# A change to a kernel

A Trainium2 kernel in raw Bass. Each change is traced through the code before it is run; then its result is given, and at the end why.

## The inputs

From the reference program:

~~~python
kernel_name = 'mk_seq_postln_d1_jaxref_r8_52e850'
~~~

The reference program's inputs, by name, type and shape:

~~~text
L0_attn_hidden: float32 [2, 1024, 128]
L0_attn_norm1_w: float32 [128]
L0_attn_norm2_w: float32 [128]
L0_attn_g_wq: float32 [128, 128]
L0_attn_g_kv_down: float32 [128, 32]
L0_attn_g_k_up: float32 [32, 32]
L0_attn_g_v_up: float32 [32, 32]
L0_attn_g_wo: float32 [128, 128]
L0_attn_l_wq: float32 [128, 128]
L0_attn_l_wk: float32 [128, 32]
L0_attn_l_wv: float32 [128, 32]
L0_attn_l_wo: float32 [128, 128]
L0_ffn_W1: float32 [512, 128]
L0_ffn_b1: float32 [512]
L0_ffn_W2: float32 [128, 512]
L0_ffn_b2: float32 [128]
~~~

## The kernel

This version passes the check below. Parts that the changes do not touch are left out, as marked.

~~~python
from contextlib import ExitStack
import numpy as np
import concourse.bass as bass
from concourse import mybir
BATCH, SEQ, D = 2, 1024, 128
HEADS, KV_HEADS, HD, LATENT, WIN = 16, 4, 8, 32, 32
GROUP = HEADS // KV_HEADS
FF = 4 * D
P = 128
TILES = BATCH * SEQ // P
KT = SEQ // P
CT = 4
CHUNK = CT * P
CHUNKS = TILES // CT
UNITS = BATCH * KV_HEADS
QW, KVW = HEADS * HD, KV_HEADS * HD
QKW = QW + KVW
QKH = HEADS + KV_HEADS
PARTS = 3
ROWS3 = PARTS * HD
STACK = PARTS * ROWS3
BANK = 512
SCALE = float(1.0 / np.sqrt(np.float32(HD)))
BASES = (1000000.0, 10000.0)
EPS_RMS, EPS_LN, EPS_Q = 1e-6, 1e-5, 1e-5
MASKED = -1e30
def score_fills():
    fills = []
    for qc in range(SEQ // CHUNK):
        lo = qc * CHUNK
        first = lo // P
        for kt in range(first + 1):
            fills += [[(h, kt, lo, CHUNK)] for h in range(GROUP)]
        fills += [[(h, first + 1, lo + P, CHUNK - P), (h, first + 3, lo + 3 * P, P)] for h in range(GROUP)]
        fills += [[(h, first + 2, lo + 2 * P, 2 * P), (h + 1, first + 2, lo + 2 * P, 2 * P)]
                  for h in range(0, GROUP, 2)]
    return fills
FILLS = score_fills()
PER_STEP = 3
STEPS = len(FILLS) // PER_STEP
FILLS_QC0 = 10
assert len(FILLS) == STEPS * PER_STEP
RING = 4
def value_groups():
    groups, found = {}, {}
    for f, fill in enumerate(FILLS):
        at = 0
        for h, kt, q0, w in fill:
            found.setdefault((f >= FILLS_QC0, kt), []).append((h, kt, q0, w, f, at))
            at += w
    for (qc, kt), pieces in found.items():
        step = min(max(p[4] for p in pieces) // PER_STEP + 1, STEPS - 1)
        groups.setdefault(step, []).append((int(qc), pieces))
    return groups
GROUPS = value_groups()
# ... lines 56 to 59 left out
        for _, pieces in groups:
# ... lines 61 to 70 left out
FREED = slots_freed()
# ... lines 72 to 75 left out
        for _, kt, q0, w in FILLS[PER_STEP * step + n]:
# ... lines 77 to 84 left out
MASKED_STEPS = [s for s in range(STEPS) if diagonal_runs(s)]
LOCAL_STEPS = 2
NEWTON = 3 + 3 * 3
ADDS = {
# ... lines 89 to 98 left out
    def __init__(self, kind, chain=None, **more):
        self.kind, self.chain, self.counts = kind, chain, {}
        self.step = more.get("step")
        self.unit = more.get("unit")
        self.qc = more.get("qc")
        self.bank = more.get("bank", chain.bank if chain else None)
        if chain:
            chain.items[kind] = self
class Chain:
    def __init__(self, what, bank, batch, half, copies):
        self.what, self.bank, self.batch, self.copies = what, bank, batch, copies
        self.half = half
        self.items = {}
def count_up(plan, so_far, times):
    per, seen = {}, {}
    for item in plan:
        for key, n in ADDS.get(item.kind, {}).items():
            per[item.bank, key] = per.get((item.bank, key), 0) + n
    for item in plan:
        for key, n in ADDS.get(item.kind, {}).items():
            at = (item.bank, key)
            seen[at] = seen.get(at, 0) + n
            item.counts[key] = (so_far.get(at, 0), per[at] if times > 1 else 0, seen[at])
    for at, n in per.items():
        so_far[at] = so_far.get(at, 0) + times * n
def place(stages, chain):
    return [(at, Item(kind, chain)) for at, kind in stages]
def merged(*placed):
    return [item for _, item in sorted((x for p in placed for x in p), key=lambda x: x[0])]
def make_plans():
# ... lines 129 to 132 left out
    last = ["O", "W", "Z", "X", "H0", "H1", "H2", "H3", "Y"]
    def staggered(kinds, chain, first, apart=1.0):
        return place([(first + apart * n, k) for n, k in enumerate(kinds)], chain)
# ... lines 136 to 138 left out
    def global_body(chain, stages):
        steps = [(float(n), Item("att", step=n % STEPS, unit=n // STEPS)) for n in range(2 * STEPS)]
        done = [(u * STEPS + s, u, qc) for u in range(2) for qc, s in enumerate((LAST_QC0, STEPS - 1))]
        outs = [(at + 0.1, Item("evac", unit=u, qc=qc)) for at, u, qc in done]
        toks = [(min(at + 2, 2 * STEPS - 1) + 0.2, Item("tok", unit=u, qc=qc, bank=7)) for at, u, qc in done]
        return merged(steps, outs, toks, place(stages, chain))
    chain = Chain("global", 7, 1, None, "dve")
# ... lines 146 to 148 left out
    chain = Chain("local", 7, 0, None, "dve")
# ... lines 150 to 152 left out
    count_up(plans["B"], so_far, 2)
    def local_steps(first, places):
        return [(at, Item("local", step=first + n)) for n, at in enumerate(places)]
    chains = [Chain("local", 6 + n, 1, n, "act") for n in range(2)]
# ... lines 157 to 168 left out
PLANS = make_plans()
def build(nc, hidden, norm1_w, norm2_w, g_wq, g_kv_down, g_k_up, g_v_up, g_wo,
          l_wq, l_wk, l_wv, l_wo, w1, b1, w2, b2, rope_tab, out):
    F32, BF16, I32 = mybir.dt.float32, mybir.dt.bfloat16, mybir.dt.int32
    ACT, ALU, AX = mybir.ActivationFunctionType, mybir.AluOpType, mybir.AxisListType
    PHASE = {"global": 0, "local": 1}
    ctx = ExitStack()
    with ctx:
        def sb(name, shape, dt=F32):
            return ctx.enter_context(nc.sbuf_tensor(name, shape, dt))
        def sem(name):
            return ctx.enter_context(nc.semaphore(name))
        def per_bank(make):
            return {bank: make(bank) for bank in (6, 7)}
        q_rows = nc.dram_tensor("q_rows", (2, UNITS, ROWS3, GROUP, SEQ), BF16, kind="Internal").ap()
        k_rows = nc.dram_tensor("k_rows", (2, UNITS, ROWS3, SEQ), BF16, kind="Internal").ap()
# ... lines 185 to 188 left out
        v_prev = sb("v_prev", [P, TILES, KVW])
        q_parts = sb("q_parts", [GROUP * ROWS3, UNITS, SEQ], BF16)
        k_parts = sb("k_parts", [KV_HEADS * ROWS3, BATCH, SEQ], BF16)
        ident = sb("ident", [P, P])
        ident_bf = sb("ident_bf", [P, P], BF16)
        ones = sb("ones", [P, P])
        band = sb("band", [P, 2, 2, GROUP * WIN], BF16)
        rope = sb("rope", [P, KT, 2, 2 * HD])
        norm_w = [sb("norm_w_global", [P, 1]), sb("norm_w_local", [P, 1])]
        wq_g = sb("wq_g", [P, QW])
        wdown = sb("wdown", [P, LATENT])
        wup = sb("wup", [LATENT, 2 * KVW])
        wqkv_l = sb("wqkv_l", [P, QKW + KVW])
# ... lines 202 to 216 left out
        square = sb("square", [P, CT, QKW])
        rot_b = sb("rot_b", [P, CT // 2, QKW])
        rest = sb("rest", [P, CT, QKW])
        sums, inverse = sb("sums", [P, CT * QKH]), sb("inverse", [P, CT * QKH])
        newton_v, newton_t = sb("newton_v", [P, CT * QKH]), sb("newton_t", [P, CT * QKH])
        stats, moments = sb("stats", [P, CT, 6]), sb("moments", [P, CT, 2])
        qs = [sb(f"qs{i}", [STACK, GROUP, SEQ], BF16) for i in range(2)]
        ks = [sb(f"ks{i}", [STACK, WIN + SEQ], BF16) for i in range(2)]
        wide = sb("wide", [P, RING * PER_STEP, BANK])
        probs = [wide[:, PER_STEP * i:PER_STEP * (i + 1), :] for i in range(RING)]
        probs_l = [wide[:, 2 * i:2 * (i + 1), :] for i in range(2)]
        h_t = {6: wide[:, 4:8, :], 7: wide[:, 8:12, :]}
        vs = [sb(f"vs{i}", [P, KT, 32]) for i in range(2)]
        v_diag = [[sb(f"v_{n}{i}", [P, KT, P]) for i in range(2)] for n in ("own", "before")]
        acc_t = [sb(f"acc_t{i}", [P, BANK]) for i in range(2)]
        sums_inv = sb("sums_inv", [P, CT * GROUP])
        ps = ctx.enter_context(nc.psum_tensor("ps", [P, 8, BANK], F32))
        ACC = 6
# ... lines 235 to 237 left out
        consts = sem("consts")
# ... lines 239 to 241 left out
        read = per_bank(lambda n: sem(f"read{n}"))
# ... lines 243 to 252 left out
        v_ready_g = sem("v_ready_g")
        scored_l, exped_l, weighted_l = sem("scored_l"), sem("exped_l"), sem("weighted_l")
        acc_read_l, out_l = sem("acc_read_l"), sem("out_l")
        inv_l = sem("inv_l")
        v_ready_l = sem("v_ready_l")
        parts_out = [[sem(f"parts_out_{ph}{b}") for b in range(BATCH)] for ph in ("global", "local")]
        stack_in = [sem(f"stack_in{u}") for u in range(2)]
        v_shifted = [sem(f"v_shifted{b}") for b in range(BATCH)]
        stored = sem("stored")
        block = ctx.enter_context(nc.Block())
        LOOPS = {"A": (0, 0), "B": (KV_HEADS, 1)}
        def value(counts, it=0):
            before, per, within = counts
            return it * per + (before + within) if per else before + within
        def tiles(chain, it, first=0, n=CT):
            at = chain.batch * KT + first
            if chain.half is None:
                return bass.ds(it * CT + at, n)
            return slice(at + chain.half * CT, at + chain.half * CT + n)
        def tokens(chain, it):
            return bass.ds(it * CHUNK, CHUNK) if chain.half is None else slice(chain.half * CHUNK, (chain.half + 1) * CHUNK)
        def bank_bf(bank):
            return ps[:, bank, :].bitcast(BF16)
        STACK_DMAS = 1 + PARTS
        OUT_DMAS = 1 + KV_HEADS
        @block.sync
        def _(sp):
            src = hidden.rearrange("b (t p) d -> p (b t) d", p=P)
            def load_x(c):
                sp.dma_start(x0[:, c * CT:(c + 1) * CT, :], src[:, c * CT:(c + 1) * CT, :]).then_inc(x_in[c], 16)
            load_x(0)
            sp.dma_start(norm_w[0][:, :], norm1_w.rearrange("(p a) -> p a", a=1)).then_inc(prep_in, 16)
            sp.dma_start(wdown[:, :], g_kv_down).then_inc(prep_in, 16)
            sp.dma_start(wup[:, 0:KVW], g_k_up).then_inc(prep_in, 16)
            sp.dma_start(wup[:, KVW:2 * KVW], g_v_up).then_inc(prep_in, 16)
            sp.dma_start(wq_g[:, :], g_wq).then_inc(prep_in, 16)
            sp.dma_start(rope[:, :, :, :], rope_tab.rearrange("(t p) h c -> p t h c", p=P)).then_inc(prep_in, 16)
            for c in range(1, CHUNKS):
                load_x(c)
            for dst, s in ((norm_w[1][:, :], norm2_w.rearrange("(p a) -> p a", a=1)),
                           (wo[0][:, :], g_wo), (wo[1][:, :], l_wo), (wqkv_l[:, 0:QW], l_wq),
                           (wqkv_l[:, QW:QKW], l_wk), (wqkv_l[:, QKW:QKW + KVW], l_wv),
                           (b2b[:, :], b2.partition_broadcast(P)),
                           (w1n[:, :, :], w1.rearrange("(a p) d -> p a d", p=P)), (w2n[:, :], w2)):
                sp.dma_start(dst, s).then_inc(rest_in, 16)
            sp.dma_start(b1c[:, :], b1.rearrange("(a p) -> p a", p=P), allow_slow_non_contiguous=True)\
                .then_inc(rest_in, 16)
            def store_parts(chain, it=0):
                out_sem = parts_out[PHASE[chain.what]][chain.batch]
                q_out, k_out = q_rows[PHASE[chain.what]], k_rows[PHASE[chain.what]]
                half = it if chain.half is None else chain.half
                tok = slice(half * CHUNK, (half + 1) * CHUNK)
                unit = chain.batch * KV_HEADS
                sp.wait_ge(read[chain.bank], value(chain.items["K"].counts["use"], it))
                sp.dma_start(k_out[unit:unit + KV_HEADS, :, tok].rearrange("u r n -> (u r) n"),
                             k_parts[:, chain.batch, tok]).then_inc(out_sem, 16)
                for g in range(KV_HEADS):
                    if g % 2 == 0:
                        sp.wait_ge(read[chain.bank], value(chain.items[f"Q{g // 2}"].counts["use"], it))
                    sp.dma_start(q_out[unit + g, :, :, tok].rearrange("r h n -> h r n"),
                                 q_parts[:, unit + g, tok]).then_inc(out_sem, 16)
            def load_stacks(phase, unit):
                u, batch = unit % 2, unit // KV_HEADS
                sp.wait_ge(parts_out[phase][batch], 2 * OUT_DMAS * 16)
                sp.wait_ge(stack_free, phase * UNITS + unit + 1)
                for j in range(PARTS):
                    sp.dma_start(ks[u][j * ROWS3:(j + 1) * ROWS3, WIN:WIN + SEQ],
                                 k_rows[phase, unit, j * HD:(j + 1) * HD, :].unsqueeze(0).broadcast_to([PARTS, HD, SEQ]))\
                        .then_inc(stack_in[u], 16)
                sp.dma_start(qs[u][:, :, :].rearrange("p h n -> p (h n)"),
                             q_rows[phase, unit].rearrange("r h n -> r (h n)").unsqueeze(0)
                             .broadcast_to([PARTS, ROWS3, GROUP * SEQ])).then_inc(stack_in[u], 16)
            def shift_v(b, chains, times):
                for chain in chains:
                    sp.wait_ge(read[chain.bank], value(chain.items["P1"].counts["use"], times - 1))
                ts = slice(b * KT, (b + 1) * KT)
                sp.dma_start(v_prev[WIN:P, ts, :], v_all[0:P - WIN, ts, :]).then_inc(v_shifted[b], 16)
                sp.dma_start(v_prev[0:WIN, b * KT + 1:(b + 1) * KT, :],
                             v_all[P - WIN:P, b * KT:(b + 1) * KT - 1, :]).then_inc(v_shifted[b], 16)
            def chains_of(name):
                return sorted({i.chain for i in PLANS[name] if i.chain}, key=lambda c: c.half or 0)
            def load_all(phase, units):
                for unit in units:
                    load_stacks(phase, unit)
            sp.wait_ge(consts, 1)
            for chain in chains_of("start"):
                store_parts(chain)
            load_all(0, [0, 1, 2])
            store_parts(chains_of("A")[0], 0)
            load_all(0, [3])
            store_parts(chains_of("A")[0], 1)
            load_all(0, [4, 5, 6])
            store_parts(chains_of("B")[0], 0)
            load_all(0, [7])
            store_parts(chains_of("B")[0], 1)
            shift_v(0, chains_of("B"), 2)
            load_all(1, [0, 1, 2, 3])
            for chain in chains_of("C"):
                store_parts(chain)
            shift_v(1, chains_of("C"), 1)
            load_all(1, [4, 5, 6, 7])
            dst = out.rearrange("b (t p) d -> p (b t) d", p=P)
            n = 0
            for name in ("D", "end"):
                for chain in chains_of(name):
                    sp.wait_ge(result[chain.bank], value(chain.items["Y"].counts["y"]))
                    sp.dma_start(dst[:, tiles(chain, 0), :], x1[:, tiles(chain, 0), :]).then_inc(stored, 16)
                    n += 16
            sp.wait_ge(stored, n)
        @block.gpsimd
        def _(pool):
            chained = [0]
            def link(ins):
                chained[0] += 1
                ins.then_inc(pool_c, 1)
                pool.wait_ge(pool_c, chained[0])
            nc.gpsimd.memset(ones[:, :], 1.0)
            nc.gpsimd.memset(ident[:, :], 0.0)
            link(nc.gpsimd.memset(ident_bf[:, :], 0.0))
            for m in (ident, ident_bf):
                last = nc.gpsimd.affine_select(out=m[:, :], in_=m[:, :], compare_op=ALU.not_equal, fill=1.0,
                                               base=0, pattern=[[-1, P]], channel_multiplier=1)
            for i in range(2):
                last = nc.gpsimd.memset(ks[i][:, 0:WIN], 0.0)
                last = nc.gpsimd.memset(vs[i][:, :, :], 1.0)
            last.then_inc(consts, 1)
            def local_constants():
                for i in range(2):
                    for n in range(2):
                        nc.gpsimd.memset(v_diag[n][i][:, :, :], 0.0)
                nc.gpsimd.memset(v_prev[:, :, :], 0.0)
                link(nc.gpsimd.memset(band[:, :, :, :], 0.0))
                for j in range(P // WIN):
                    rows = slice(j * WIN, (j + 1) * WIN)
                    half = band[rows, :, 0, :].rearrange("p t (h q) -> p t h q", h=GROUP)
                    nc.gpsimd.affine_select(out=half, in_=half, compare_op=ALU.is_ge, fill=MASKED, base=0,
                                            pattern=[[0, 2], [0, GROUP], [1, WIN]], channel_multiplier=-1)
                    half = band[rows, :, 1, :].rearrange("p t (h q) -> p t h q", h=GROUP)
                    nc.gpsimd.affine_select(out=half, in_=half, compare_op=ALU.is_gt, fill=MASKED, base=0,
                                            pattern=[[0, 2], [0, GROUP], [-1, WIN]], channel_multiplier=1)
                    for i in range(2):
                        for n in range(2):
                            first = 1 if (n, j) == (1, 0) else 0
                            last = nc.gpsimd.memset(v_diag[n][i][rows, first:, j * WIN + HD:(j + 1) * WIN], 1.0)
                last.then_inc(consts, 1)
                pool.wait_ge(consts, 2)
            def current_outputs(item, it):
                nc.gpsimd.tensor_copy(o_cur[:, :, :], heads_out[:, tiles(item.chain, it), :]).then_inc(o_ready, 1)
            def mask(unit, s):
                pool.wait_ge(exped_g, unit * STEPS + s + 1)
                pool.sem_inc(pool_go, 1)
                for first, n, cols in diagonal_runs(s):
                    for at in cols:
                        blk = probs[s % RING][:, first:first + n, at:at + P]
                        last = nc.gpsimd.affine_select(out=blk, in_=blk, compare_op=ALU.is_ge, fill=0.0, base=0,
                                                       pattern=[[0, n], [1, P]], channel_multiplier=-1)
                last.then_inc(masked_g, 1)
            local_constants()
            for name, (before, batch) in LOOPS.items():
                if name == "B":
                    pool.wait_ge(read[7], value(PLANS["A"][-1].counts["use"], 1))
                with pool.Fori(0, 2) as it:
                    for item in PLANS[name]:
                        if item.kind == "att":
                            unit = it * 2 + (before + item.unit)
                            if item.step == 0:
                                pool.wait_ge(evac_g, unit * 2 + 1)
                                src = v_all[:, batch * KT:(batch + 1) * KT, bass.ds((it * 2 + item.unit) * HD, HD)]
                                nc.gpsimd.tensor_copy(vs[item.unit][:, :, 0:HD], src).then_inc(v_ready_g, 1)
                            if item.step in MASKED_STEPS:
                                mask(unit, item.step)
                        elif item.kind == "ocur":
                            current_outputs(item, it)
            def build_v_diag(unit):
                b, g = unit // KV_HEADS, unit % KV_HEADS
                if unit >= 2:
                    pool.wait_ge(weighted_l, LOCAL_STEPS * (unit - 1))
                if g == 0:
                    pool.wait_ge(v_shifted[b], 32)
                for n, v in ((0, v_all), (1, v_prev)):
                    for j in range(P // WIN):
                        rows = slice(j * WIN, (j + 1) * WIN)
                        last = nc.gpsimd.tensor_copy(v_diag[n][unit % 2][rows, :, j * WIN:j * WIN + HD],
                                                     v[rows, b * KT:(b + 1) * KT, g * HD:(g + 1) * HD])
                last.then_inc(v_ready_l, 1)
                pool.wait_ge(v_ready_l, unit + 1)
            pool.wait_ge(masked_g, UNITS * len(MASKED_STEPS))
            for name in ("C", "D"):
                for item in PLANS[name]:
# ... lines 442 to 448 left out
        def _(act):
            def copy(item, dst, src, **more):
                n = item.bank
                act.wait_ge(filled[n], value(item.counts["use"]))
                nc.scalar.activation(dst, src, more.pop("func", ACT.Copy), **more).then_inc(read[n], 1)
            def side(item):
                c = item.chain
                if c is None or c.copies != "act":
                    return
                n, kind = c.bank, item.kind
                if kind == "O":
                    copy(item, o_t[n][:, :], ps[:, n, :])
                elif kind == "X" and c.what == "tail":
                    copy(item, xn_t[n][:, :], ps[:, n, :])
                elif kind == "X":
                    copy(item, xn_t[n][:, :], ps[:, n, :], scale=norm_w[PHASE[c.what]][:, :])
                elif kind == "L":
                    copy(item, lat_t[n][:, :], ps[0:LATENT, n, :])
                elif kind in ("Q0", "Q1"):
                    g = c.batch * KV_HEADS + 2 * int(kind[1])
                    copy(item, q_parts[:, g:g + 2, tokens(c, 0)],
                         bank_bf(n)[0:GROUP * ROWS3, :].rearrange("p (g n) -> p g n", g=2))
                elif kind in ("H0", "H1", "H2", "H3"):
                    f = int(kind[1])
                    copy(item, h_t[n][:, f, :], ps[:, n, :], func=ACT.Relu, bias=b1c[:, f:f + 1])
            act.wait_ge(prep_in, 6 * 16)
            for item in PLANS["start"]:
                side(item)
            for name, (before, _) in LOOPS.items():
                with act.Fori(0, 2) as it:
                    for item in PLANS[name]:
                        if item.kind == "att":
                            step = (it * 2 + (before + item.unit)) * STEPS + item.step
                            act.wait_ge(scored_g, step + 1)
                            act.wait_ge(p_free_g, step + 1)
                            slot = (item.step % 2) * PER_STEP
                            nc.scalar.activation(probs[item.step % RING][:, :, :], ps[:, slot:slot + PER_STEP, :],
                                                 ACT.Exp, scale=SCALE).then_inc(exped_g, 1)
            act.wait_ge(rest_in, 10 * 16)
            act.wait_ge(parts_out[0][1], 2 * OUT_DMAS * 16)
            for name in ("C", "D", "end"):
                for item in PLANS[name]:
                    if item.kind == "local":
                        s = item.step % LOCAL_STEPS
                        act.wait_ge(scored_l, item.step + 1)
                        if item.step >= 2:
                            act.wait_ge(weighted_l, item.step - 1)
                        nc.scalar.activation(probs_l[s][:, :, :], ps[:, 2 * s:2 * s + 2, :], ACT.Exp, scale=SCALE)\
                            .then_inc(exped_l, 1)
                    else:
                        side(item)
        @block.vector
        def _(dve):
            def linker(item, it):
                sem_, total = dve_link[item.bank], ADDS[item.kind]["link"]
                start, n = value(item.counts["link"], it) - total, [0]
                def link(ins):
                    n[0] += 1
                    ins.then_inc(sem_, 1)
                    dve.wait_ge(sem_, start + n[0])
                def done():
                    assert n[0] == total, (item.kind, n[0])
                return link, done
            def inverse_root(link, y, total, scale, eps):
                n = y.shape[1]
                v, t = newton_v[:, 0:n], newton_t[:, 0:n]
                link(nc.vector.tensor_scalar(v, total, scale, eps, ALU.mult, ALU.add))
                link(nc.vector.tensor_scalar(t.bitcast(I32), v.bitcast(I32), 1, None, ALU.logical_shift_right))
                link(nc.vector.tensor_scalar(y.bitcast(I32), t.bitcast(I32), -1.0, float(0x5F3759DF), ALU.mult, ALU.add))
                for _ in range(3):
                    link(nc.vector.tensor_tensor(t, y, y, ALU.mult))
                    link(nc.vector.scalar_tensor_tensor(out=t, in0=t, scalar=-0.5, in1=v, op0=ALU.mult, op1=ALU.mult))
                    link(nc.vector.scalar_tensor_tensor(out=y, in0=t, scalar=1.5, in1=y, op0=ALU.add, op1=ALU.mult))
            def of_heads(x):
                return x.rearrange("p t (h d) -> p (t h) d", d=HD)
            def wide_bank(n):
                return ps[:, n, :].rearrange("p (t d) -> p t d", d=D)
            def filled_by_pe(item, it):
                dve.wait_ge(filled[item.bank], value(item.counts["use"], it))
            def copy(item, it, dst, src):
                filled_by_pe(item, it)
                nc.vector.tensor_copy(dst, src).then_inc(read[item.bank], 1)
# ... lines 531 to 640 left out
            def normalised(o, dst, link):
                inv = sums_inv[:, :].rearrange("p (t h) -> p t h", h=GROUP)
                link(nc.vector.reciprocal(inv, o[:, :, :, HD]))
                return nc.vector.tensor_tensor(dst.rearrange("p t (h d) -> p t h d", d=HD), o[:, :, :, 0:HD],
                                               inv.unsqueeze(3).broadcast_to([P, CT, GROUP, HD]), ALU.mult)
# ... lines 646 to 703 left out
                        def link(ins):
                            ins.then_inc(inv_l, 1)
                            dve.wait_ge(inv_l, item.step + 1)
# ... lines 707 to 718 left out
        def _(pe):
            def bank_free(item, it):
                before = value(item.counts["use"], it) - 1
                if not isinstance(before, int) or before > 0:
                    pe.wait_ge(read[item.bank], before)
            def transposes(bank, src):
                for t in range(CT):
                    ins = nc.tensor.transpose(ps[:, bank, t * P:(t + 1) * P], src(t), ident[:, :])
                return ins
            def side(item, it=0):
# ... lines 729 to 732 left out
                if kind == "O":
                    if c.half is None:
                        pe.wait_ge(o_ready, value(c.items["ocur"].counts["ocur"], it))
                        ins = transposes(n, lambda t: o_cur[:, t, :])
                    else:
                        if c.what == "tail":
                            pe.wait_ge(out_l, (c.batch + 1) * KV_HEADS * LOCAL_STEPS)
                        ins = transposes(n, lambda t: heads_out[:, tiles(c, 0, t, 1), :].rearrange("p a d -> p (a d)"))
                elif kind == "W":
# ... lines 742 to 744 left out
                elif kind == "X":
                    pe.wait_ge(xs_ready[n], value(c.items["Z" if c.what == "tail" else "F"].counts["xs"], it))
                    ins = transposes(n, lambda t: xs[n][:, t, :])
                elif kind == "L":
# ... lines 749 to 758 left out
                elif kind in ("K", "Q0", "Q1"):
                    if kind == "K":
                        pe.wait_ge(parts_ready[n], value(c.items["N2"].counts["parts"], it))
                    for g, first in enumerate([HEADS] if kind == "K" else [2 * int(kind[1]) * GROUP, (2 * int(kind[1]) + 1) * GROUP]):
                        for t in range(CT):
# ... lines 764 to 774 left out
                elif kind == "gamma":
                    pe.wait_ge(w_sums, 1)
                    ins = nc.tensor.matmul(ps[:, n, 0:2], ones[:, :], wsum[:, :], start=True, stop=True)
                elif kind == "wt1":
                    pe.wait_ge(w_ternary, 1)
                    ins = transposes(n, lambda t: w1n[:, t, :])
                elif kind == "wt2":
                    ins = transposes(n, lambda t: w2n[:, t * P:(t + 1) * P])
                elif kind == "tok":
                    pe.wait_ge(evac_g, item.out_unit * 2 + (item.qc + 4))
                    ins = transposes(n, lambda t: acc_t[item.qc][:, t * P:(t + 1) * P])
                ins.then_inc(filled[n], 1)
            def scores(u, s, pairs):
                if s == 0:
                    pe.wait_ge(stack_in[u], pairs * (16 * STACK_DMAS))
                for n in range(PER_STEP):
                    at = 0
                    for h, kt, q0, w in FILLS[PER_STEP * s + n]:
                        ins = nc.tensor.matmul(ps[:, (s % 2) * PER_STEP + n, at:at + w],
                                               ks[u][:, WIN + kt * P:WIN + (kt + 1) * P], qs[u][:, h, q0:q0 + w],
                                               start=True, stop=True)
                        at += w
                ins.then_inc(scored_g, 1)
            def weighted(u, s, unit):
                for n, (qc, pieces) in enumerate(GROUPS.get(s, [])):
                    if n == 0:
                        if s == min(GROUPS):
                            pe.wait_ge(v_ready_g, unit + 1)
                    last = max(fill for _, _, _, _, fill, _ in pieces) // PER_STEP
                    if last == s:
                        pe.wait_ge(exped_g, unit * STEPS + s + 1)
                    masked = sum(m <= last for m in MASKED_STEPS)
                    if masked:
                        pe.wait_ge(masked_g, unit * len(MASKED_STEPS) + masked)
                    kt = pieces[0][1]
                    if kt == 0:
                        pe.wait_ge(evac_g, unit * 2 + (qc + 3))
                    for h, kt, q0, w, fill, at in pieces:
                        to = q0 - qc * CHUNK
# ... lines 814 to 818 left out
                if FREED[s]:
                    ins.then_inc(p_free_g, FREED[s])
            pe.wait_ge(consts, 1)
            pe.wait_ge(prep_in, 6 * 16)
            pe.sem_inc(stack_free, 2)
            pe.sem_inc(p_free_g, RING)
# ... lines 825 to 828 left out
            for name, (before, _) in LOOPS.items():
                if name == "B":
                    pe.wait_ge(rest_in, 10 * 16)
                with pe.Fori(0, 2) as it:
                    for item in PLANS[name]:
                        if item.kind == "att":
                            u, s = item.unit, item.step
                            unit = it * 2 + (before + u)
                            pairs = it + (before // 2 + 1)
                            pe.wait_ge(exped_g, unit * STEPS + s + 1)
                            if s + 2 < STEPS:
                                scores(u, s + 2, pairs)
# ... lines 841 to 852 left out
            def local_scores(step):
                unit, s = divmod(step, LOCAL_STEPS)
                u = unit % 2
                if step >= 2:
                    pe.wait_ge(exped_l, step - 1)
                if s == 0:
                    pe.wait_ge(stack_in[u], (UNITS // 2 + unit // 2 + 1) * 16 * STACK_DMAS)
                for n in range(2):
                    bank = 2 * s + n
                    nc.tensor.matmul(ps[:, bank, :], ident_bf[:, :], band[:, :, :, :].rearrange("p a b c -> p (a b c)"),
                                     start=True, stop=False, skip_group_check=True)
                    for k2 in range(2):
                        for half in range(2):
                            for j in range(P // WIN):
                                c = (CT * s + 2 * n + k2) * P + j * WIN
                                first = WIN + c if half == 0 else c
                                col = (k2 * 2 + half) * P
                                ins = nc.tensor.matmul(ps[WIN * j:WIN * (j + 1), bank, col:col + P],
                                                       ks[u][:, first:first + WIN], qs[u][:, :, c:c + WIN],
                                                       start=False, stop=(k2 == 1 and half == 1), skip_group_check=True)
                ins.then_inc(scored_l, 1)
            def local_weighted(step):
                unit, s = divmod(step, LOCAL_STEPS)
                pe.wait_ge(exped_l, step + 1)
                if step >= 2:
                    pe.wait_ge(acc_read_l, step - 1)
                if s == 0:
                    pe.wait_ge(v_ready_l, unit + 1)
                for t in range(CT):
                    for half in range(2):
                        ins = nc.tensor.matmul(ps[:, 4 + s, t * P:(t + 1) * P], v_diag[half][unit % 2][:, s * CT + t, :],
                                               probs_l[s][:, t // 2, ((t % 2) * 2 + half) * P:((t % 2) * 2 + half + 1) * P],
                                               start=half == 0, stop=half == 1)
                        if s == 1 and t == half == 0:
                            ins.then_inc(stack_free, 1)
                ins.then_inc(weighted_l, 1)
            pe.wait_ge(consts, 2)
            pe.wait_ge(read[7], value(PLANS["B"][-1].counts["use"], 1))
            for name in ("C", "D", "end"):
                steps = [item.step for item in PLANS[name] if item.kind == "local"]
# ... lines 893 to 902 left out
_INS = ["L0_attn_hidden", "L0_attn_norm1_w", "L0_attn_norm2_w", "L0_attn_g_wq", "L0_attn_g_kv_down",
        "L0_attn_g_k_up", "L0_attn_g_v_up", "L0_attn_g_wo", "L0_attn_l_wq", "L0_attn_l_wk", "L0_attn_l_wv",
        "L0_attn_l_wo", "L0_ffn_W1", "L0_ffn_b1", "L0_ffn_W2", "L0_ffn_b2"]
def rope_table():
    tab = np.zeros((SEQ, 2, 2 * HD), np.float32)
    for n, base in enumerate(BASES):
        inv = np.float32(1.0) / np.float32(base) ** (np.arange(0, HD, 2, dtype=np.float32) / np.float32(HD))
        angle = np.arange(SEQ, dtype=np.float32)[:, None] * inv[None, :].astype(np.float32)
        tab[:, n, 0:HD] = np.repeat(np.cos(angle), 2, axis=1)
        tab[:, n, HD:HD + HD // 2] = -np.sin(angle)
        tab[:, n, HD + HD // 2:] = np.sin(angle)
    return tab
def kernel(**inputs):
# ... lines 916 to 921 left out
    for name in _INS:
        a = _np.ascontiguousarray(inputs[name])
        arrays[f"in_{name}"] = a
        args.append(nc.dram_tensor(f"in_{name}", a.shape, _mybir.dt.from_np(a.dtype), kind="ExternalInput").ap())
    tab = rope_table()
    arrays["in_rope"] = tab
    args.append(nc.dram_tensor("in_rope", tab.shape, _mybir.dt.from_np(tab.dtype), kind="ExternalInput").ap())
    out = nc.dram_tensor("out_0", (BATCH, SEQ, D), _mybir.dt.float32, kind="ExternalOutput").ap()
# ... lines 930 to 933 left out
~~~

## The check

Each version is built for the chip and then run in the instruction-level simulator with its race detector on. The run must end, and the outputs must be finite and agree with the reference within bounds. A version can fail by a data race, a semaphore race, a deadlock, NaN or inf, wrong values, a read of memory that it has not written, or a refusal by the build. The simulator fills memory that was never written with NaN and refuses most reads of bytes that still belong to an earlier tile.

## Change 1, to the kernel above

~~~diff
--- before.py
+++ after.py
@@ -192,7 +192,6 @@
         ident = sb("ident", [P, P])
         ident_bf = sb("ident_bf", [P, P], BF16)
         ones = sb("ones", [P, P])
-        band = sb("band", [P, 2, 2, GROUP * WIN], BF16)
         rope = sb("rope", [P, KT, 2, 2 * HD])
         norm_w = [sb("norm_w_global", [P, 1]), sb("norm_w_local", [P, 1])]
         wq_g = sb("wq_g", [P, QW])
@@ -220,8 +219,9 @@
         sums, inverse = sb("sums", [P, CT * QKH]), sb("inverse", [P, CT * QKH])
         newton_v, newton_t = sb("newton_v", [P, CT * QKH]), sb("newton_t", [P, CT * QKH])
         stats, moments = sb("stats", [P, CT, 6]), sb("moments", [P, CT, 2])
-        qs = [sb(f"qs{i}", [STACK, GROUP, SEQ], BF16) for i in range(2)]
-        ks = [sb(f"ks{i}", [STACK, WIN + SEQ], BF16) for i in range(2)]
+        qs = [sb(f"qs{i}", [P, GROUP, SEQ], BF16) for i in range(2)]
+        ks = [sb(f"ks{i}", [P, WIN + SEQ], BF16) for i in range(2)]
+        kb = [sb(f"kb{i}", [P, WIN + SEQ], BF16) for i in range(2)]
         wide = sb("wide", [P, RING * PER_STEP, BANK])
         probs = [wide[:, PER_STEP * i:PER_STEP * (i + 1), :] for i in range(RING)]
         probs_l = [wide[:, 2 * i:2 * (i + 1), :] for i in range(2)]
@@ -273,7 +273,8 @@
             return bass.ds(it * CHUNK, CHUNK) if chain.half is None else slice(chain.half * CHUNK, (chain.half + 1) * CHUNK)
         def bank_bf(bank):
             return ps[:, bank, :].bitcast(BF16)
-        STACK_DMAS = 1 + PARTS
+        HALF_DMAS = 2 * PARTS
+        LOCAL_DMAS = 1 + 2 * PARTS
         OUT_DMAS = 1 + KV_HEADS
         @block.sync
         def _(sp):
@@ -297,31 +298,42 @@
                 sp.dma_start(dst, s).then_inc(rest_in, 16)
             sp.dma_start(b1c[:, :], b1.rearrange("(a p) -> p a", p=P), allow_slow_non_contiguous=True)\
                 .then_inc(rest_in, 16)
-            def store_parts(chain, it=0):
-                out_sem = parts_out[PHASE[chain.what]][chain.batch]
-                q_out, k_out = q_rows[PHASE[chain.what]], k_rows[PHASE[chain.what]]
+            stores = {(phase, b): 0 for phase in range(2) for b in range(BATCH)}
+            def store(chain, stage, it=0):
+                phase, b = PHASE[chain.what], chain.batch
                 half = it if chain.half is None else chain.half
                 tok = slice(half * CHUNK, (half + 1) * CHUNK)
-                unit = chain.batch * KV_HEADS
-                sp.wait_ge(read[chain.bank], value(chain.items["K"].counts["use"], it))
-                sp.dma_start(k_out[unit:unit + KV_HEADS, :, tok].rearrange("u r n -> (u r) n"),
-                             k_parts[:, chain.batch, tok]).then_inc(out_sem, 16)
-                for g in range(KV_HEADS):
-                    if g % 2 == 0:
-                        sp.wait_ge(read[chain.bank], value(chain.items[f"Q{g // 2}"].counts["use"], it))
-                    sp.dma_start(q_out[unit + g, :, :, tok].rearrange("r h n -> h r n"),
-                                 q_parts[:, unit + g, tok]).then_inc(out_sem, 16)
-            def load_stacks(phase, unit):
+                unit = b * KV_HEADS
+                sp.wait_ge(read[chain.bank], value(chain.items[stage].counts["use"], it))
+                if stage == "K":
+                    sp.dma_start(k_rows[phase, unit:unit + KV_HEADS, :, tok].rearrange("u r n -> (u r) n"),
+                                 k_parts[:, b, tok]).then_inc(parts_out[phase][b], 16)
+                    stores[phase, b] += 1
+                else:
+                    for g in range(unit + 2 * int(stage[1]), unit + 2 * int(stage[1]) + 2):
+                        sp.dma_start(q_rows[phase, g, :, :, tok].rearrange("r h n -> h r n"), q_parts[:, g, tok])\
+                            .then_inc(parts_out[phase][b], 16)
+                        stores[phase, b] += 1
+            def store_all(chain, it=0):
+                for stage in ("K", "Q0", "Q1"):
+                    store(chain, stage, it)
+            def load_stacks(phase, unit, first=0, n=SEQ):
                 u, batch = unit % 2, unit // KV_HEADS
-                sp.wait_ge(parts_out[phase][batch], 2 * OUT_DMAS * 16)
+                sp.wait_ge(parts_out[phase][batch], stores[phase, batch] * 16)
                 sp.wait_ge(stack_free, phase * UNITS + unit + 1)
-                for j in range(PARTS):
-                    sp.dma_start(ks[u][j * ROWS3:(j + 1) * ROWS3, WIN:WIN + SEQ],
-                                 k_rows[phase, unit, j * HD:(j + 1) * HD, :].unsqueeze(0).broadcast_to([PARTS, HD, SEQ]))\
-                        .then_inc(stack_in[u], 16)
-                sp.dma_start(qs[u][:, :, :].rearrange("p h n -> p (h n)"),
-                             q_rows[phase, unit].rearrange("r h n -> r (h n)").unsqueeze(0)
-                             .broadcast_to([PARTS, ROWS3, GROUP * SEQ])).then_inc(stack_in[u], 16)
+                for dst in (ks, kb)[:phase + 1]:
+                    for j in range(PARTS):
+                        sp.dma_start(dst[u][j * ROWS3:(j + 1) * ROWS3, WIN + first:WIN + first + n],
+                                     k_rows[phase, unit, j * HD:(j + 1) * HD, first:first + n].unsqueeze(0)
+                                     .broadcast_to([PARTS, HD, n])).then_inc(stack_in[u], 16)
+                if n == SEQ:
+                    sp.dma_start(qs[u][0:STACK, :, :].rearrange("p h n -> p (h n)"),
+                                 q_rows[phase, unit].rearrange("r h n -> r (h n)").unsqueeze(0)
+                                 .broadcast_to([PARTS, ROWS3, GROUP * SEQ])).then_inc(stack_in[u], 16)
+                else:
+                    for j in range(PARTS):
+                        sp.dma_start(qs[u][j * ROWS3:(j + 1) * ROWS3, :, first:first + n],
+                                     q_rows[phase, unit, :, :, first:first + n]).then_inc(stack_in[u], 16)
             def shift_v(b, chains, times):
                 for chain in chains:
                     sp.wait_ge(read[chain.bank], value(chain.items["P1"].counts["use"], times - 1))
@@ -331,26 +343,38 @@
                              v_all[P - WIN:P, b * KT:(b + 1) * KT - 1, :]).then_inc(v_shifted[b], 16)
             def chains_of(name):
                 return sorted({i.chain for i in PLANS[name] if i.chain}, key=lambda c: c.half or 0)
-            def load_all(phase, units):
+            def load_global(*units):
                 for unit in units:
-                    load_stacks(phase, unit)
-            sp.wait_ge(consts, 1)
-            for chain in chains_of("start"):
-                store_parts(chain)
-            load_all(0, [0, 1, 2])
-            store_parts(chains_of("A")[0], 0)
-            load_all(0, [3])
-            store_parts(chains_of("A")[0], 1)
-            load_all(0, [4, 5, 6])
-            store_parts(chains_of("B")[0], 0)
-            load_all(0, [7])
-            store_parts(chains_of("B")[0], 1)
+                    for first in (0, CHUNK):
+                        load_stacks(0, unit, first, CHUNK)
+            def load_local(*units):
+                for unit in units:
+                    load_stacks(1, unit)
+            sp.wait_ge(consts, 2)
+            c0, c1 = chains_of("start")
+            store(c0, "K")
+            store(c0, "Q0")
+            load_stacks(0, 0, 0, CHUNK)
+            store(c1, "K")
+            store(c1, "Q0")
+            load_stacks(0, 0, CHUNK, CHUNK)
+            load_global(1)
+            store(c0, "Q1")
+            store(c1, "Q1")
+            load_global(2)
+            store_all(chains_of("A")[0], 0)
+            load_global(3)
+            store_all(chains_of("A")[0], 1)
+            load_global(4, 5, 6)
+            store_all(chains_of("B")[0], 0)
+            load_global(7)
+            store_all(chains_of("B")[0], 1)
             shift_v(0, chains_of("B"), 2)
-            load_all(1, [0, 1, 2, 3])
+            load_local(0, 1, 2, 3)
             for chain in chains_of("C"):
-                store_parts(chain)
+                store_all(chain)
             shift_v(1, chains_of("C"), 1)
-            load_all(1, [4, 5, 6, 7])
+            load_local(4, 5, 6, 7)
             dst = out.rearrange("b (t p) d -> p (b t) d", p=P)
             n = 0
             for name in ("D", "end"):
@@ -373,23 +397,32 @@
                 last = nc.gpsimd.affine_select(out=m[:, :], in_=m[:, :], compare_op=ALU.not_equal, fill=1.0,
                                                base=0, pattern=[[-1, P]], channel_multiplier=1)
             for i in range(2):
-                last = nc.gpsimd.memset(ks[i][:, 0:WIN], 0.0)
-                last = nc.gpsimd.memset(vs[i][:, :, :], 1.0)
+                nc.gpsimd.memset(vs[i][:, :, :], 1.0)
+                nc.gpsimd.memset(ks[i][:, :], 0.0)
+                ins = nc.gpsimd.memset(kb[i][:, :], 0.0)
+            link(ins)
+            for i in range(2):
+                last = nc.gpsimd.memset(qs[i][2 * WIN:P, :, :], 0.0)
             last.then_inc(consts, 1)
+            pool.wait_ge(consts, 1)
             def local_constants():
                 for i in range(2):
                     for n in range(2):
                         nc.gpsimd.memset(v_diag[n][i][:, :, :], 0.0)
-                nc.gpsimd.memset(v_prev[:, :, :], 0.0)
-                link(nc.gpsimd.memset(band[:, :, :, :], 0.0))
+                link(nc.gpsimd.memset(v_prev[:, :, :], 0.0))
+                rows = slice(P - WIN, P)
+                for i in range(2):
+                    place = qs[i][rows, :, :].rearrange("p h (b q) -> p (h b) q", q=WIN)
+                    nc.gpsimd.affine_select(out=place, in_=place, compare_op=ALU.not_equal, fill=1.0, base=0,
+                                            pattern=[[0, GROUP * SEQ // WIN], [1, WIN]], channel_multiplier=-1)
+                    own = ks[i][rows, :].rearrange("p (b k) -> p b k", k=WIN)
+                    nc.gpsimd.affine_select(out=own, in_=own, compare_op=ALU.is_ge, fill=MASKED, base=0,
+                                            pattern=[[0, 1 + SEQ // WIN], [-1, WIN]], channel_multiplier=1)
+                    old = kb[i][rows, :].rearrange("p (b k) -> p b k", k=WIN)
+                    nc.gpsimd.affine_select(out=old, in_=old, compare_op=ALU.is_gt, fill=MASKED, base=0,
+                                            pattern=[[0, 1 + SEQ // WIN], [1, WIN]], channel_multiplier=-1)
                 for j in range(P // WIN):
                     rows = slice(j * WIN, (j + 1) * WIN)
-                    half = band[rows, :, 0, :].rearrange("p t (h q) -> p t h q", h=GROUP)
-                    nc.gpsimd.affine_select(out=half, in_=half, compare_op=ALU.is_ge, fill=MASKED, base=0,
-                                            pattern=[[0, 2], [0, GROUP], [1, WIN]], channel_multiplier=-1)
-                    half = band[rows, :, 1, :].rearrange("p t (h q) -> p t h q", h=GROUP)
-                    nc.gpsimd.affine_select(out=half, in_=half, compare_op=ALU.is_gt, fill=MASKED, base=0,
-                                            pattern=[[0, 2], [0, GROUP], [-1, WIN]], channel_multiplier=1)
                     for i in range(2):
                         for n in range(2):
                             first = 1 if (n, j) == (1, 0) else 0
@@ -786,12 +819,14 @@
                 ins.then_inc(filled[n], 1)
             def scores(u, s, pairs):
                 if s == 0:
-                    pe.wait_ge(stack_in[u], pairs * (16 * STACK_DMAS))
+                    pe.wait_ge(stack_in[u], pairs * (32 * HALF_DMAS) - 16 * HALF_DMAS)
+                elif s == FILLS_QC0 // PER_STEP:
+                    pe.wait_ge(stack_in[u], pairs * (32 * HALF_DMAS))
                 for n in range(PER_STEP):
                     at = 0
                     for h, kt, q0, w in FILLS[PER_STEP * s + n]:
                         ins = nc.tensor.matmul(ps[:, (s % 2) * PER_STEP + n, at:at + w],
-                                               ks[u][:, WIN + kt * P:WIN + (kt + 1) * P], qs[u][:, h, q0:q0 + w],
+                                               ks[u][0:STACK, WIN + kt * P:WIN + (kt + 1) * P], qs[u][0:STACK, h, q0:q0 + w],
                                                start=True, stop=True)
                         at += w
                 ins.then_inc(scored_g, 1)
@@ -856,20 +891,18 @@
                 if step >= 2:
                     pe.wait_ge(exped_l, step - 1)
                 if s == 0:
-                    pe.wait_ge(stack_in[u], (UNITS // 2 + unit // 2 + 1) * 16 * STACK_DMAS)
+                    pe.wait_ge(stack_in[u], UNITS // 2 * 32 * HALF_DMAS + (unit // 2 + 1) * 16 * LOCAL_DMAS)
                 for n in range(2):
                     bank = 2 * s + n
-                    nc.tensor.matmul(ps[:, bank, :], ident_bf[:, :], band[:, :, :, :].rearrange("p a b c -> p (a b c)"),
-                                     start=True, stop=False, skip_group_check=True)
                     for k2 in range(2):
-                        for half in range(2):
+                        for half, keys in enumerate((ks, kb)):
                             for j in range(P // WIN):
                                 c = (CT * s + 2 * n + k2) * P + j * WIN
                                 first = WIN + c if half == 0 else c
                                 col = (k2 * 2 + half) * P
                                 ins = nc.tensor.matmul(ps[WIN * j:WIN * (j + 1), bank, col:col + P],
-                                                       ks[u][:, first:first + WIN], qs[u][:, :, c:c + WIN],
-                                                       start=False, stop=(k2 == 1 and half == 1), skip_group_check=True)
+                                                       keys[u][:, first:first + WIN], qs[u][:, :, c:c + WIN],
+                                                       start=True, stop=True)
                 ins.then_inc(scored_l, 1)
             def local_weighted(step):
                 unit, s = divmod(step, LOCAL_STEPS)
~~~

### Trace

1. The diff, hunk by hunk.
- `band` is removed.
- `qs`, `ks` grow from 72 to 128 partitions, and `kb` (2 × [128, 1056] bf16) is new.
- `STACK_DMAS` becomes `HALF_DMAS` = 6 and `LOCAL_DMAS` = 7.
- SP: `store` works per stage and counts in `stores`. `load_stacks` takes a column range and also fills `kb` in phase 1. The order of stores and loads changes, and SP waits for `consts` 2.
- Pool: zeroes `ks`, `kb` and `qs[64:128]`, then writes mask patterns into rows 96..127.
- PE global: slices `0:STACK`, with two waits on `stack_in[u]` per unit.
- PE local: the band matmul goes, 128 rows are contracted, half 1 reads `kb`, and every matmul has `start=True, stop=True`.

2. Space and legality. A tensor's bytes are reserved on all partitions, so 72 to 128 rows costs nothing. `kb` costs 2 × 1056 × 2 = 4224 bytes and `band` returns 1024, a net 3200 bytes per partition. No total can be formed from the print. The new Pool memsets and selects touch only SBUF, at start partitions 0, 64 and 96. `(h b)` merges evenly: row stride 1024 = 32 blocks of 32.

3. Do the masks hold the same function? The removed band code uses `base=0` for each 32-row slice, so the channel index counts from the slice start.
- `place` writes 1.0 where q == r, over zeros.
- `own` keeps 0 where r − k >= 0 and otherwise puts −1e30. The product at output row k, query q is `ks[96+q, k]`, masked for k > q. The old band kept q − k >= 0, so this is the same.
- `old` keeps k − r > 0; the old band kept k − q > 0, also the same.
- Blocks start at multiples of 32 for both `WIN + c` and `c`. At c = 0, half 1 reads `kb` columns 0..31: zeros in the data rows, pattern in rows 96..127.

The mask arithmetic is right.

4. Is every contracted row written? Rows 0..71 come from DMA. Rows 72..95 are zero in `ks`, `kb` (full memset) and `qs` (memset from 64). Rows 96..127 are patterned. `qs` rows 64..71 get both a memset and a DMA, but SP has `sp.wait_ge(consts, 2)` before any load. DMAs never touch rows 96..127, so the patterns survive the global phase. No NaN enters here.

5. Pool order. `link(ins)` follows the `ks`/`kb` memsets. The `qs` memsets end in `last.then_inc(consts, 1)` and `pool.wait_ge(consts, 1)`, before the selects. The `v_diag` zeroing is followed by `link(...v_prev...)` before the 1.0 memsets. The waits separate each rewrite from its predecessor. Pool waits on nothing from SP here, so `consts` 2 arrives without a cycle.

6. PSUM in `local_scores`. Four 128-column blocks in four quadrants of one bank are each written once with `start=True, stop=True`. The Trainium skill's PSUM page says such a start clears bits over the bank × quadrant, but not data. No later matmul accumulates onto those blocks, so the earlier ones keep their values. The removed matmul carried no wait; `exped_l` and `stack_in` remain.

7. Stores at SP. c0 K and Q0 give 1 + 2 = 3 stores, so the first load waits `parts_out` 48. After c1 K and Q0 the wait is 96. After both Q1 it is 160 = 2·5·16, which matches ACT's unchanged `2 * OUT_DMAS * 16`. Each wait covers everything SP has issued so far on that semaphore, so no later store can supply its count. Q0 stores units 0 and 1, exactly what is loaded before Q1; unit 2 comes after.

8. Totals of `stack_in[u]`. A global half is 3 `ks` + 3 `qs` = 6 DMAs = 96. A unit is 192, and `pairs * (32 * HALF_DMAS)` gives 192, 384, 576, 768. A local unit is 3 + 3 + 1 = 7 DMAs, so the first local wait is 768 + 112 = 880. Totals agree, so no hang follows from counts.

9. Which fills need the second half? qc 0 has 4 + 4 + 2 = 10 fills, with keys and queries below column 512. Steps 0..2 use fills 0..8. Step 3 uses 9..11 and waits at `FILLS_QC0 // PER_STEP` = 3. The split is placed correctly.

10. Can the half wait be met by the wrong increments? Unit 1, u = 1, pairs = 1: at s = 0 PE waits `stack_in[1] >= 192 - 96` = 96. SP runs `load_global(1)`: six DMAs for columns 0..511, then six for 512..1023, all `.then_inc(stack_in[u], 16)`. Between the halves SP executes only `parts_out >= 96`, already met, and `stack_free >= 2`, already met by `pe.sem_inc(stack_free, 2)`. Neither waits for the first half to land, so twelve DMAs can be in flight on one semaphore.

11. Does the queue order close it? The Trainium skill's DMA page says completion is not FIFO per issuing engine, that each engine posts its own +1, and that two in-flight DMAs sharing a semaphore can let an earlier threshold pass too soon. Five first-half DMAs (80) plus 16 increments from the second half reach 96 while the sixth, a `qs[1]` write, is unfinished. PE then reads `qs[1][0:72, h, 0:512]` unsafely. Nothing after the `stack_in` wait confirms the first half specifically.

12. The same for other trips. Unit 0: c1's waits on `read` and stores stand between the halves, but none of them waits on `stack_in[0]`, so its order is also unproven. Unit 2: threshold 192 + 96 = 288, with both halves issued back to back. Unit 7: 768 − 96 = 672, the same shape. The old code waited only on full totals, and `stack_free` held back the next unit on that semaphore. The new midpoint loses this.

13. Buffer reuse. `stack_free` still gates both halves of the next unit. `kb` reads precede the gating matmul like `ks` reads; the remaining interleaving of local steps is partly left out and is not judged.

14. Weighing: masks, shapes, totals and store counts close. The midpoint wait on `stack_in[u]`, which increments of either half can meet, stays open in every global unit. The forecast is a semaphore race there, with the resulting `qs`/`ks` data race as the second label.

Verdict before the run: it fails with a semaphore race (chance of passing: 12 in 100).

### Result

The version failed with a semaphore race.

~~~text
SemaphoreRace: SP (I-93) increments semaphore 142:stack_in0 from 96 to 112 and is not ordered after PE (I-2811)'s wait for it >= 96, which can be met by SP (I-80) (incremented it to 16), SP (I-81) (incremented it to 32), SP (I-82) (incremented it to 48), SP (I-83) (incremented it to 64), SP (I-84) (incremented it to 80), SP (I-85) (incremented it to 96) and also by SP (I-81) (incremented it to 32), SP (I-82) (incremented it to 48), SP (I-83) (incremented it to 64), SP (I-84) (incremented it to 80), SP (I-85) (incremented it to 96) and this update: on hardware the wait may pass after either.
~~~

## Trying a fix

Step 12 found this for unit 0: SP I-80 to I-85 are its first six DMAs on `stack_in0`, SP I-93 the first of its second half, and PE I-2811 the midpoint wait for 96. Each half needs its own semaphore; every global unit shares the slip.

~~~diff
--- before.py
+++ after.py
@@ -258,4 +258,5 @@
         parts_out = [[sem(f"parts_out_{ph}{b}") for b in range(BATCH)] for ph in ("global", "local")]
         stack_in = [sem(f"stack_in{u}") for u in range(2)]
+        stack_late = [sem(f"stack_late{u}") for u in range(2)]
         v_shifted = [sem(f"v_shifted{b}") for b in range(BATCH)]
         stored = sem("stored")
@@ -320,4 +321,5 @@
             def load_stacks(phase, unit, first=0, n=SEQ):
                 u, batch = unit % 2, unit // KV_HEADS
+                landed = stack_late[u] if first else stack_in[u]
                 sp.wait_ge(parts_out[phase][batch], stores[phase, batch] * 16)
                 sp.wait_ge(stack_free, phase * UNITS + unit + 1)
@@ -326,5 +328,5 @@
                         sp.dma_start(dst[u][j * ROWS3:(j + 1) * ROWS3, WIN + first:WIN + first + n],
                                      k_rows[phase, unit, j * HD:(j + 1) * HD, first:first + n].unsqueeze(0)
-                                     .broadcast_to([PARTS, HD, n])).then_inc(stack_in[u], 16)
+                                     .broadcast_to([PARTS, HD, n])).then_inc(landed, 16)
                 if n == SEQ:
                     sp.dma_start(qs[u][0:STACK, :, :].rearrange("p h n -> p (h n)"),
@@ -334,5 +336,5 @@
                     for j in range(PARTS):
                         sp.dma_start(qs[u][j * ROWS3:(j + 1) * ROWS3, :, first:first + n],
-                                     q_rows[phase, unit, :, :, first:first + n]).then_inc(stack_in[u], 16)
+                                     q_rows[phase, unit, :, :, first:first + n]).then_inc(landed, 16)
             def shift_v(b, chains, times):
                 for chain in chains:
@@ -820,7 +822,7 @@
             def scores(u, s, pairs):
                 if s == 0:
-                    pe.wait_ge(stack_in[u], pairs * (32 * HALF_DMAS) - 16 * HALF_DMAS)
+                    pe.wait_ge(stack_in[u], pairs * (16 * HALF_DMAS))
                 elif s == FILLS_QC0 // PER_STEP:
-                    pe.wait_ge(stack_in[u], pairs * (32 * HALF_DMAS))
+                    pe.wait_ge(stack_late[u], pairs * (16 * HALF_DMAS))
                 for n in range(PER_STEP):
                     at = 0
@@ -892,5 +894,5 @@
                     pe.wait_ge(exped_l, step - 1)
                 if s == 0:
-                    pe.wait_ge(stack_in[u], UNITS // 2 * 32 * HALF_DMAS + (unit // 2 + 1) * 16 * LOCAL_DMAS)
+                    pe.wait_ge(stack_in[u], UNITS // 2 * 16 * HALF_DMAS + (unit // 2 + 1) * 16 * LOCAL_DMAS)
                 for n in range(2):
                     bank = 2 * s + n
~~~

Each global half now adds 96 to its own semaphore, so PE waits for 96, 192, 288 and 384 on both. The first local wait becomes 384 + 112 = 496. The next unit's increments stay behind `stack_free`, which likely follows both waits, its global increment being left out. Two more semaphores should fit the 256. The remaining risk is a fault hidden in the local phase, which the printed waits make unlikely. Chance of passing: 85 in 100.

The patched version passed the check.

The pass confirms that the two semaphores remove the reported race and that the totals, 496 included, end the run; the patched version was not run on a chip. It cures the fault and keeps the early start on a first half, at the price of two semaphores. That `stack_free` follows both waits was a guess at left-out lines; the pass agrees with it. No hunk was tested alone.

## Why change 1 failed

The rule is that of a wait for at least a count of DMA increments: an increment it did not count must be ordered after the wait, or after the increments that it counted. SP's order of issue gives neither, as the Trainium skill's DMA page says of DMAs that share a semaphore.

Before the change, PE waited for a unit's full total, and `stack_free` held back the next unit's increments. With the change, a chip could read `ks` or `qs` before a first-half DMA has landed; that harm was not run.

The trace in hindsight. The cause was reached before the run. Steps 10 and 11 decided it, worked on unit 1; the message shows unit 0, the case of step 12, where the c1 stores and waits in between do not help. Thresholds 96, 288 and 672 for units 0, 2 and 7, ten fills in qc 0, and 880 for the first local wait hold for the failing version. The `qs`/`ks` data race, the second label of step 14, was not reported. The patched version's pass supports the mask, store-count and space steps, and the local steps that step 13 left unjudged raised no fault.

To carry over. When one batch of DMAs is split into parts that are waited for separately, check whether a later part's increments of the same semaphore are ordered after the earlier wait, or after the increments that it counts; without either order, a threshold below the total in flight does not identify which DMAs landed.
